# A change to a kernel

A Trainium2 kernel in raw Bass. Each change is traced through the code before it is run; then its result is given, and at the end why.

## The inputs

From the reference program:

~~~python
kernel_name = 'mk_seq_preln_d1_jaxref_r4_f49497'
_drawn_inputs = setup_inputs
def setup_inputs(seed: int=0):
    np.random.seed(seed)
    _w = jnp.asarray
    def _L0_attn_setup():
        import jax, jax.numpy as jnp
        import numpy as np
        D_MODEL = 512
        GN_EPS = 1e-05
        key = jax.random.key(seed)
        ks = jax.random.split(key, 6)
        B, T, D = (4, 512, D_MODEL)
        s = 1.0 / np.sqrt(D)
        return {'x': jax.random.normal(ks[0], (B, T, D), dtype=jnp.float32), 'Wr': jax.random.normal(ks[1], (D, D), dtype=jnp.float32) * s, 'Wk': jax.random.normal(ks[2], (D, D), dtype=jnp.float32) * s, 'Wv': jax.random.normal(ks[3], (D, D), dtype=jnp.float32) * s, 'Wo': jax.random.normal(ks[4], (D, D), dtype=jnp.float32) * s, 'decay': jnp.ones((D,), dtype=jnp.float32) * 0.99, 'gn_weight': jnp.ones((D,), dtype=jnp.float32), 'gn_bias': jnp.zeros((D,), dtype=jnp.float32)}
    _L0_attn_in = _L0_attn_setup()
    def _L0_ffn_setup():
        import jax, jax.numpy as jnp
        import numpy as np
        E = 64
        K = 4
        H = 512
        I = 384
        C = 64
        B, S = (1, 512)
        key = jax.random.key(seed)
        ks = jax.random.split(key, 8)
        sh = 1.0 / np.sqrt(H).astype(np.float32)
        si = 1.0 / np.sqrt(I).astype(np.float32)
        return {'x': jax.random.normal(ks[0], (B, S, H), jnp.float32), 'w_router': jax.random.normal(ks[1], (E, H), jnp.float32) * sh, 'w_gate': jax.random.normal(ks[2], (E, H, I), jnp.float32) * sh, 'w_up': jax.random.normal(ks[3], (E, H, I), jnp.float32) * sh, 'w_down': jax.random.normal(ks[4], (E, I, H), jnp.float32) * si, 'w_sh_gate': jax.random.normal(ks[5], (H, I), jnp.float32) * sh, 'w_sh_up': jax.random.normal(ks[6], (H, I), jnp.float32) * sh, 'w_sh_down': jax.random.normal(ks[7], (I, H), jnp.float32) * si}
    _L0_ffn_in = _L0_ffn_setup()
    _d = {'L0_attn_x': _L0_attn_in['x'], 'L0_attn_Wr': _L0_attn_in['Wr'], 'L0_attn_Wk': _L0_attn_in['Wk'], 'L0_attn_Wv': _L0_attn_in['Wv'], 'L0_attn_Wo': _L0_attn_in['Wo'], 'L0_attn_decay': _L0_attn_in['decay'], 'L0_attn_gn_weight': _L0_attn_in['gn_weight'], 'L0_attn_gn_bias': _L0_attn_in['gn_bias'], 'L0_ffn_w_router': _L0_ffn_in['w_router'], 'L0_ffn_w_gate': _L0_ffn_in['w_gate'], 'L0_ffn_w_up': _L0_ffn_in['w_up'], 'L0_ffn_w_down': _L0_ffn_in['w_down'], 'L0_ffn_w_sh_gate': _L0_ffn_in['w_sh_gate'], 'L0_ffn_w_sh_up': _L0_ffn_in['w_sh_up'], 'L0_ffn_w_sh_down': _L0_ffn_in['w_sh_down']}
    _x0 = _d['L0_attn_x']
    _d['L0_attn_x'] = jax.random.normal(jax.random.fold_in(jax.random.key(seed), 1), (2, 1024, 512), dtype=_x0.dtype)
    del _x0
    return _d
def setup_inputs(seed=0):
    import zlib
    import numpy as np
    out = dict(_drawn_inputs(seed))
    spreads = {'L0_attn_decay': (0.9900000095367432, 0.2),
     'L0_attn_gn_weight': (1.0, 0.2),
     'L0_attn_gn_bias': (0.0, 0.1)}
    factors = {}
    for name, (base, spread) in spreads.items():
        noise = np.random.default_rng([zlib.crc32(name.encode()), seed]).standard_normal(out[name].shape)
        drawn = base * np.exp(spread * noise) if base else spread * noise
        out[name] = jnp.asarray(drawn.astype(out[name].dtype))
    for name, factor in factors.items():
        out[name] = (out[name] * factor).astype(out[name].dtype)
    return out
~~~

## The kernel

This version passes the check below. Parts that the changes do not touch are left out, as marked.

~~~python
from contextlib import ExitStack
import concourse.bass as bass
from concourse import mybir
F32 = mybir.dt.float32
F32R = mybir.dt.float32r
U32 = mybir.dt.uint32
I32 = mybir.dt.int32
ALU = mybir.AluOpType
ACT = mybir.ActivationFunctionType
AX = mybir.AxisListType
P = 128
SEQS, T, D = 2, 1024, 512
TOKENS = SEQS * T
KC = D // P
TILES = T // P
HALF = 512
STEPS = KC * T // HALF
E, TOPK, I, C = 64, 4, 384, 64
IC = I // P
# ... lines 20 to 29 left out
def moe_block(nc, x, wr, wk, wv, wo, decay, gn_w, gn_b, w_router, w_gate, w_up, w_down,
# ... lines 31 to 33 left out
    with ExitStack() as ctx:
        def sem(name):
            return ctx.enter_context(nc.semaphore(name))
        def sem2(name):
            return [sem(f"{name}{u}") for u in range(2)]
        bank = [ctx.enter_context(nc.psum_tensor(f"bank{i}", [P, 512], F32)) for i in range(8)]
        ps_r, ps_k, ps_v, ps_t = bank[0:2], bank[2:4], bank[4:6], bank[6:8]
        ps_y, ps_l, ps_mean = [ps_r[0], ps_v[0], ps_r[1], ps_v[1]], ps_k, ps_k[1]
# ... lines 42 to 44 left out
        def room(size):
            at = top[0]
            top[0] += size
            return at
        def tile(name, shape, dt=F32, at=None):
            size = 4
            for n in shape[1:]:
                size *= n
            return nc.alloc_sbuf_tensor_at(name, shape, dt, offset=room((size + 31) // 32 * 32) if at is None else at)
# ... lines 54 to 59 left out
        gnw_sb, gnb_sb = tile("gnw_sb", [P, KC]), tile("gnb_sb", [P, KC])
        ramp = tile("ramp", [P, HALF])
        router_sb = tile("router_sb", [P, KC, E])
        wo_hi, wo_lo = tile("wo_hi", [P, KC, D], F32R), tile("wo_lo", [P, KC, D], F32R)
        row_w, row_b = tile("row_w", [P, D]), tile("row_b", [P, D])
        w_at = [room(2 * 3 * W * 4) for _ in range(2)]
        w_hi, w_lo = ([tile(f"{n}_{part}", [P, KC, D], F32R, at=w_at[0] + (3 * side + i) * 2 * K4)
                       for i, n in enumerate(("wr", "wv", "wk"))] for side, part in enumerate(("hi", "lo")))
        x_lo = [tile(f"x_lo{k}", [P, T], F32R, at=w_at[0] + 12 * K4 + k * K4) for k in range(KC)]
        ring_at = w_at[0] + 16 * K4
        RING = 4
        ring = [tile(f"ring{i}", [P, D], at=ring_at + i * 2048) for i in range(RING)]
        assert ring_at + RING * 2048 <= top[0]
        xhi_at = room(4 * K4)
        x_hi = tile("x_hi", [P, KC, T], F32R, at=xhi_at)
        scale_at, inv_at, out_at = room(4 * K4), room(4 * K4), room(8 * K4)
        scale, inv = tile("scale", [P, KC, T], at=scale_at), tile("inv", [P, KC, T], at=inv_at)
        out_hi, out_lo = (tile(f"out_{n}", [P, KC, T], F32R, at=out_at + i * 4 * K4) for i, n in enumerate(("hi", "lo")))
        raw = [tile(f"{n}_raw", [P, KC, D], at=out_at + i * 2 * K4) for i, n in enumerate(("wr", "wv", "wk", "wo"))]
        rx_at, vx_at, st_at = room(K4), room(K4), room(K4)
        r_sb = [tile(f"r_sb{u}", [P, HALF], at=rx_at + u * 2048) for u in range(2)]
        v_sb = [tile(f"v_sb{u}", [P, HALF], at=vx_at + u * 2048) for u in range(2)]
        state = [tile(f"state{u}", [P, HALF], at=st_at + u * 2048) for u in range(2)]
        carry = tile("carry", [P, KC])
        row = tile("row", [P, D], at=st_at)
        pos_i = tile("pos_i", [P, T], I32, at=st_at)
        xin_at, xn_at, xw_at = room(K4), room(K4), room(K4)
        xin = [tile(f"xin{u}", [P, D], at=xin_at + u * 2048) for u in range(2)]
        xn = [tile(f"xn{u}", [P, D], at=xn_at + u * 2048) for u in range(2)]
        kv = tile("kv", [P, HALF], at=xw_at)
        x2_second = tile("x2_second", [P, TILES, D], at=inv_at)
        x2 = [ring[n % RING] for n in range(TILES)] + [x2_second[:, n, :] for n in range(TILES)]
        xw_spots = [xw_at, xw_at + 2048, vx_at, vx_at + 2048]
        xw_ring = [tile(f"xw_ring{i}", [P, D], at=a) for i, a in enumerate(xw_spots)]
        xw = [xw_ring[n % 4] for n in range(TILES)] + [tile(f"xw{n}", [P, D], at=(xin_at if n < 2 else scale_at) + n * 2048) for n in range(TILES)]
        xwT_ring = [tile(f"xwT{i}", [P, KC, P], at=a) for i, a in enumerate((rx_at, rx_at + 2048, vx_at, vx_at + 2048))]
# ... lines 96 to 108 left out
        pick8 = tile("pick8", [P, TILES, 8])
        mask = tile("mask", [P, TILES, E], at=xn_at)
        wgt = tile("wgt", [P, TILES, E], at=xn_at + 2048)
        wsum = tile("wsum", [P, TILES, 1])
        key = tile("key", [P, HALF], at=xin_at)
        best = tile("best", [P, C])
        cand = tile("cand", [E, 3 * C])
        slots = tile("slots", [E, C], )
        bump = tile("bump", [E, C])
        tok2 = tile("tok2", [E, 2, C])
        idx = tile("idx", [P, E], U32)
        pair_idx = tile("pair_idx", [P, E // 2], U32)
        gidx = [tile(f"gidx{u}", [P, 1], U32) for u in range(2)]
        sidx = [tile(f"sidx{u}", [C, 1], U32) for u in range(2)]
        wcol = [tile(f"wcol{u}", [P, 1]) for u in range(2)]
        arena_end = top[0]
# ... lines 125 to 131 stand in the diff
        yA = [tile(f"yA{u}", [C, D]) for u in range(2)]
        yB = [tile(f"yB{u}", [C, D]) for u in range(2)]
        yS = tile("yS", [P, D])
        assert top[0] <= out_at
        w_at.append(out_at)
        assert out_at + 2 * 3 * W * 4 <= vx_at
        w_sb = [tile(f"w_sb{n}", [P, 2, 3, W], at=a) for n, a in enumerate(w_at)]
        xg = [tile(f"xg{u}", [P, ROW], at=xn_at + u * ROW * 4) for u in range(2)]
        assert xn_at + 2 * ROW * 4 <= xw_at + K4
        ctx.enter_context(nc.sbuf_tensor("arena", [P, (arena_end - nc.sbuf_base + 3) // 4], F32))
        def slot(r, u):
            return w_sb[(2 * r + u) % 3]
        def gate_up(r, u, e, which):
            return slot(r, u)[:, e, which, :].rearrange("p (c n) -> p c n", c=KC)
        def down(r, u, e):
            return slot(r, u)[:, e, 2, :].rearrange("p (c n) -> p c n", c=IC)
        sh_gu = [sh_sb[:, w, :].rearrange("p (c n) -> p c n", c=KC) for w in range(2)]
        sh_dn = sh_sb[:, 2, :].rearrange("p (c n) -> p c n", c=IC)
        def chunk(ap, c, n=KC):
            return ap.rearrange("p (m c) -> p c m", c=n)[:, c, :]
        def need(eng, s, v):
            if not isinstance(v, int) or v > 0:
                eng.wait_ge(s, v)
        dec_in, vectors_in = sem("dec_in"), sem("vectors_in")
        raw_in = [sem(f"raw_in{i}") for i in range(4)]
        router_in = sem("router_in")
        sh_full = sem("sh_full")
        ident_steps = sem("ident_steps")
        const_ready = sem("const_ready")
# ... lines 161 to 166 stand in the diff
        var_ready, rstd_ready = sem("var_ready"), sem("rstd_ready")
        shift_ready = sem("shift_ready")
        xn_ready = sem("xn_ready")
        xn_turned = sem("xn_turned")
        xhi_ready, xlo_ready = sem("xhi_ready"), sem("xlo_ready")
        inv_ready = sem("inv_ready")
        r_ready, k_ready, v_ready = sem("r_ready"), sem("k_ready"), sem("v_ready")
        sig_done, vcopy_done = sem("sig_done"), sem("vcopy_done")
        rscaled, vscaled = sem("rscaled"), sem("vscaled")
        kv_done, out_done = sem("kv_done"), sem("out_done")
        dve_seq = sem("dve_seq")
        pool_seq = sem("pool_seq")
        gpart_ready = sem("gpart_ready")
        gmean_ready = sem("gmean_ready")
        stat_done = sem("stat_done")
        outhi_done, outlo_done = sem("outhi_done"), sem("outlo_done")
# ... lines 183 to 185 left out
        x2_done, xw_ready = sem("x2_done"), sem("xw_ready")
        xw_turned, xwT_ready = sem("xw_turned"), sem("xwT_ready")
        logit_ready, logit_copied = sem("logit_ready"), sem("logit_copied")
        x2_stored, xw_stored, xwT_stored = ([sem(f"{n}{i}") for i in range(4)] for n in ("x2_stored", "xw_stored", "xwT_stored"))
# ... lines 190 to 215 left out
        class Steps:
            def __init__(self, eng, s):
                self.eng, self.s, self.base, self.n = eng, s, 0, 0
            def then(self, ins, apart=False):
                self.n += 1
                ins.then_inc(self.s, 1)
# ... lines 222 to 228 left out
        def _(sp):
            def load_x(n, place):
                dst, full, _ = place(n)
                sp.dma_start(dst[:, :], x[n * P:(n + 1) * P, :]).then_inc(full, 16)
            def wait(s, v):
                need(sp, s, v)
                if not isinstance(v, int):
                    sp.nop(nofuse=True)
            def load_matrix(j, r, u, k):
                wait((g_ready, u_ready, d_ready)[k][1 - u], j - 1 + u)
                m = j * 6 + (u * 3 + k)
                for n in range(2 * PIECES):
# ... lines 241 to 247 left out
                    sp.dma_start(slot(r, u)[:, e, k, cols], src[:, cols]).then_inc(w_full[n], 16)
            def load_shared_tile(j):
                wait(u_ready[2], j)
                sp.dma_start(xS[:, :, :].rearrange("p c t -> p (c t)"),
                             xt_dram[bass.ds(j, 1)].rearrange("a p n -> (a p) n")).then_inc(xS_full, 16)
            for n in range(2):
                load_x(n, xin_place)
            sp.dma_start(dec[:, 0, :], decay.rearrange("(p c) -> p c", c=KC)).then_inc(dec_in, 16)
            for n in range(2, 4):
                load_x(n, xin_place)
            for i, w in enumerate((wr, wv, wk)):
                sp.dma_start(raw[i][:, :, :], w.rearrange("(p c) n -> p c n", c=KC)).then_inc(raw_in[i], 16)
            sp.dma_start(gnw_sb[:, :], gn_w.rearrange("(p c) -> p c", c=KC)).then_inc(vectors_in, 16)
            sp.dma_start(gnb_sb[:, :], gn_b.rearrange("(p c) -> p c", c=KC)).then_inc(vectors_in, 16)
            sp.dma_start(raw[3][:, :, :], wo.rearrange("(p c) n -> p c n", c=KC)).then_inc(raw_in[3], 16)
            for n in range(4, 6):
                load_x(n, xin_place)
            sp.dma_start(router_sb[:, :, :], w_router.rearrange("(p c) n -> p c n", c=KC)).then_inc(router_in, 16)
            for n in range(6, TILES + 2):
                sp.wait_ge(xn_ready, n - 6 + 1 if n < TILES else n - TILES + 5)
                load_x(n, xin_place)
            sp.wait_ge(xn_ready, TILES)
            for n in range(RING):
                load_x(n, xc_place)
            for n in range(RING, TILES):
                sp.wait_ge(xn_ready, TILES + n - RING + 1)
                load_x(TILES + n - 2, xin_place)
                sp.wait_ge(x2_stored[n % RING], 16)
                sp.wait_ge(xw_ready, n - RING + 1)
                load_x(n, xc_place)
            for n in range(2 * TILES - 2, 2 * TILES):
                sp.wait_ge(xn_ready, n - 1)
                load_x(n, xin_place)
            sp.wait_ge(vscaled, 2 * STEPS)
            for n in range(TILES, 2 * TILES, 2):
# ... lines 283 to 299 stand in the diff
                    if k == 0:
                        load_shared_tile(j)
            def group(j, r, last=False):
                for k in range(3):
                    load_matrix(j, r, 1, k)
                if not last:
                    load_even_pair(j + 1, (r + 1) % 3)
            load_even_pair(1, 1)
            with sp.Fori(0, (GROUPS - 4) // 3) as i:
                for n in range(3):
                    group(i * 3 + (n + 1), (n + 1) % 3)
            for j in range(GROUPS - 3, GROUPS):
                group(j, j % 3, last=j == GROUPS - 1)
        @block.gpsimd
        def _(pool):
            seq = Steps(pool, pool_seq)
            pool.iota(pos_i[:, :], pattern=[[1, T]], base=0, channel_multiplier=0).then_inc(const_ready, 1)
            pool.memset(minus_half[:, :], -0.5)
            pool.memset(ident[:, :], 0.0).then_inc(ident_steps, 1)
            pool.wait_ge(ident_steps, 1)
            pool.affine_select(out=ident[:, :], in_=ident[:, :], compare_op=ALU.not_equal, fill=1.0,
                               base=0, pattern=[[-1, P]], channel_multiplier=1).then_inc(ident_steps, 1)
            norms = [0]
            def powers(count):
                for _ in range(count):
                    n = norms[0]
                    pool.wait_ge(var_ready, n + 1)
                    pool.tensor_tensor(rstd[n % 4][:, :], var_eps[n % 4][:, :], minus_half[:, :],
                                       ALU.pow).then_inc(rstd_ready, 1)
                    norms[0] += 1
# ... lines 330 to 339 stand in the diff
                    ins = pool.tensor_tensor(w_lo[i][:, c, :], raw[i][:, c, :], w_hi[i][:, c, :].bitcast(F32), ALU.subtract)
                ins.then_inc(lo_ready, 1)
            def scale_step(s):
                u, b, c = s % 2, s // STEPS, s % KC
                h = s % STEPS // KC
                t = slice(h * HALF, (h + 1) * HALF)
                pool.wait_ge(vcopy_done, s + 1)
                if b == 0:
                    pool.wait_ge(inv_ready, s + 1)
                pool.tensor_tensor(v_sb[u][:, :], v_sb[u][:, :], inv[:, c, t], ALU.mult).then_inc(vscaled, 1)
                pool.wait_ge(sig_done, s + 1)
                pool.tensor_tensor(r_sb[u][:, :], r_sb[u][:, :], scale[:, c, t], ALU.mult).then_inc(rscaled, 1)
            def out_low(s):
                u, c, h = s % 2, s % KC, s % STEPS // KC
                t = slice(h * HALF, (h + 1) * HALF)
                pool.wait_ge(outhi_done, s + 1)
                pool.tensor_tensor(out_lo[:, c, t], r_sb[u][:, :], out_hi[:, c, t].bitcast(F32),
                                   ALU.subtract).then_inc(outlo_done, 1)
# ... lines 358 to 371 left out
            def shift_x():
                u = norms[0] % 4
                powers(1)
# ... lines 375 to 380 left out
            for s in range(STEPS):
                scale_step(s)
                if s < 2:
                    powers(1)
# ... lines 385 to 392 left out
            powers(2)
            add_row(0)
            add_row(1)
            for i in range(TILES):
                powers(1)
# ... lines 398 to 411 left out
            powers(1)
            add_row(TILES)
            add_row(TILES + 1)
            for n in range(TILES, 2 * TILES):
                powers(1)
# ... lines 417 to 446 left out
            for i in range(4):
                pool.wait_ge(x2_stored[i], 16 * SEQS * TILES // 4)
                pool.wait_ge(xw_stored[i], 16 * SEQS * TILES // 4)
            pool.wait_ge(wgt_stored, 16 * SEQS)
# ... lines 451 to 466 left out
        def _(act):
            def turned_x(n):
                bank_n = n % 2 if n < TILES else 1
                act.wait_ge(xn_turned, n + 1)
                if n == TILES:
                    act.wait_ge(k_ready, STEPS)
                i = n % TILES
                act.activation(x_hi[:, :, i * P:(i + 1) * P], ps_t[bank_n][:, :].rearrange("p (c t) -> p c t", c=KC),
                               ACT.Copy).then_inc(xhi_ready, 1)
            def step(s):
                u = s % 2
                act.wait_ge(r_ready, s + 1)
                need(act, outlo_done, s - 1)
                need(act, stat_done, s - 1)
                if s == STEPS:
                    act.wait_ge(logit_ready, TILES)
                    for i in range(4):
                        act.wait_ge(xwT_stored[i], 16 * TILES // 4)
                act.activation(r_sb[u][:, :], ps_r[u][:, :], ACT.Sigmoid).then_inc(sig_done, 1)
                act.wait_ge(v_ready, s + 1)
                need(act, kv_done, s - 1)
                if s == STEPS:
                    act.wait_ge(xw_turned, TILES)
                    for i in range(4):
                        act.wait_ge(xw_stored[i], 16 * TILES // 4)
                act.activation(v_sb[u][:, :], ps_v[u][:, :], ACT.Copy).then_inc(vcopy_done, 1)
            def out_high(s):
# ... lines 494 to 500 stand in the diff
            def norm_x(n, m):
                u = (TILES + 2 + m) % 4
                act.wait_ge(shift_ready, n - TILES)
                act.wait_ge(xn_turned, n - 1)
                act.activation(xn[n % 2][:, :], xin_place(n)[0][:, :], ACT.Identity, scale=rstd[u][:, :],
                               bias=shift[u][:, :]).then_inc(xn_ready, 1)
            def turned_xw(n):
                b = n // TILES
                rows = slice(n * P, (n + 1) * P)
                act.wait_ge(x2_done, n + 1)
                act.dma_start(out[rows, :], x2[n][:, :]).then_inc(x2_stored[n % 4], 16)
                act.wait_ge(xw_ready, n + 1)
                act.dma_start(xw_dram[rows, 0:D], xw[n][:, :]).then_inc(xw_stored[n % 4], 16)
                act.wait_ge(xw_turned, n + 1)
                if n % TILES == 0:
                    act.wait_ge(outlo_done, (b + 1) * STEPS)
                last = n - (2 if n < TILES else 4)
                if 0 <= last and not TILES <= n < TILES + 4:
                    act.wait_ge(logit_ready, last + 1)
                    act.wait_ge(xwT_stored[last % 4], 16 * (last // 4 + 1))
                act.activation(xwT[n][:, :, :], ps_t[n % 2 if b else 0][:, :].rearrange("p (c t) -> p c t", c=KC),
                               ACT.Copy).then_inc(xwT_ready, 1)
                act.wait_ge(xwT_ready, n + 1)
                act.dma_start(xt_dram[n], xwT[n][:, :, :].rearrange("p c t -> p (c t)")).then_inc(xwT_stored[n % 4], 16)
# ... lines 525 to 530 stand in the diff
                turned_x(n)
                if n == 1:
                    act.wait_ge(setup, 2)
                    act.activation(dec[:, 3, :], dec[:, 2, :], ACT.Ln).then_inc(setup, 1)
                if n < 3:
                    act.wait_ge(raw_in[n], 16)
                    act.activation(w_hi[n][:, :, :], raw[n][:, :, :], ACT.Copy).then_inc(hi_ready, 1)
            act.wait_ge(setup, 3)
            act.wait_ge(const_ready, 1)
            for c in range(KC):
                act.activation(scale[:, c, :], pos_i[:, :], ACT.Exp, scale=dec[:, 3, c:c + 1]).then_inc(setup, 1)
# ... lines 542 to 558 stand in the diff
            out_high(STEPS - 1)
# ... lines 560 to 570 stand in the diff
                    out_high(s - 1)
                if s == STEPS + 1:
                    exponentials(0)
            out_high(2 * STEPS - 1)
            for n in range(TILES, 2 * TILES):
                turned_xw(n)
            exponentials(1)
            def turned_tokens(j, u):
                act.wait_ge(xg_turned[u], j + 1)
                need(act, u_ready[u], j)
                act.activation(xT[u][:, :, :], ps_xt[:, :].rearrange("p (c t) -> p c t", c=KC),
                               ACT.Copy).then_inc(xT_ready[u], 1)
            def silu(j, n, u):
                act.wait_ge(g_ready[n], j + 1)
                need(act, gu_ready[n], j)
                act.activation(sg[n][:, :], ps_g[u][:, 0:I], ACT.Silu).then_inc(sg_ready[n], 1)
            def group(j, last=False):
                def y_even(u):
                    act.wait_ge(d_ready[u], j + 1)
                    act.wait_ge(wcol_ready[u], j + 1)
                    need(act, added, (j - 1) * ADDS + (2 * u + 2) * ADD)
                    act.activation(yA[u][:, :], ps_d[0][0:C, :], ACT.Copy, scale=wcol[u][0:C, :]).then_inc(yA_ready[u], 1)
                if not isinstance(j, int) or j:
                    silu(j, 2, 1)
                silu(j, 0, 0)
                act.wait_ge(d_ready[2], j + 1)
                need(act, added, (j - 1) * ADDS + ADD)
                act.activation(yS[:, :], ps_d[1][:, :], ACT.Copy).then_inc(yS_ready, 1)
                y_even(0)
                if not last:
                    turned_tokens(j + 1, 0)
                silu(j, 1, 0)
# ... lines 603 to 608 stand in the diff
            group(0)
            with act.Fori(1, GROUPS - 1) as j:
                group(j)
            group(GROUPS - 1, last=True)
        @block.vector
        def _(dve):
            seq = Steps(dve, dve_seq)
            norms = [0, 0]
            def give_variance(var):
                dve.tensor_scalar(var_eps[norms[0] % 4][:, :], var, LN_EPS, None, ALU.add).then_inc(var_ready, 1)
                norms[0] += 1
            def take_power():
                norms[1] += 1
                dve.wait_ge(rstd_ready, norms[1])
                return rstd[(norms[1] - 1) % 4]
            def row_stats(src, shifted=False):
# ... lines 625 to 630 left out
            def normalise(src, dst):
                u = norms[1] % 4
                r = take_power()
                return dve.tensor_scalar(dst[:, :], src[:, :], mv[u][:, 0:1], r[:, :], ALU.subtract, ALU.mult)
            def x_stats(n):
                x_tile, full, value = xin_place(n)
                dve.wait_ge(full, value)
                row_stats(x_tile, shifted=n > TILES)
            def x_norm(n):
                need(dve, xn_turned, n - 1)
                normalise(xin_place(n)[0], xn[n % 2]).then_inc(xn_ready, 1)
            def x_low(n):
                bank_n = n % 2 if n < TILES else 1
                i = n % TILES
                dve.wait_ge(xhi_ready, n + 1)
                if n == TILES:
                    dve.wait_ge(k_ready, STEPS)
                for k in range(KC):
                    t = slice(i * P, (i + 1) * P)
                    ins = dve.tensor_tensor(x_lo[k][:, t], ps_t[bank_n][:, k * P:(k + 1) * P],
                                            x_hi[:, k, t].bitcast(F32), ALU.subtract)
                ins.then_inc(xlo_ready, 1)
# ... lines 653 to 656 left out
            def step(s):
# ... lines 658 to 660 left out
                dve.tensor_tensor(kv[:, :], ps_k[u][:, :], v_sb[u][:, :], ALU.mult).then_inc(kv_done, 1)
# ... lines 662 to 667 left out
                dve.tensor_tensor(r_sb[u][:, :], state[u][:, :], r_sb[u][:, :], ALU.mult).then_inc(out_done, 1)
                dve.wait_ge(out_done, s + 1)
# ... lines 670 to 674 left out
            def partition_variance(b):
# ... lines 676 to 678 left out
                seq.then(dve.tensor_tensor(gtmp[:, 1:2], gmv[:, 0:1], gtmp[:, 0:1], ALU.subtract))
# ... lines 680 to 684 left out
            def sequence_row(b):
                seq.then(dve.tensor_copy(grstd[:, :], take_power()[:, :]))
                seq.then(dve.tensor_tensor(grow[:, :], gtmp[:, 0:1], grstd[:, :], ALU.mult))
                if b == 0:
                    dve.wait_ge(rows_copied, 2)
                seq.then(dve.tensor_scalar(row[:, :], row_w[:, :], grow[:, :], None, ALU.mult))
                dve.tensor_tensor(row[:, :], row_b[:, :], row[:, :], ALU.subtract).then_inc(row_ready, 1)
# ... lines 692 to 698 left out
            def second_norm(n):
                if 4 <= n < TILES:
                    dve.wait_ge(xw_turned, n - 3)
                    dve.wait_ge(xw_stored[n % 4], 16)
# ... lines 703 to 706 left out
            def pick(b, h):
# ... lines 708 to 716 left out
                dve.tensor_tensor(wgt[:, tiles, :], logits[:, tiles, 0:E],
                                  top8[:, tiles, 0:1].to_broadcast([P, TILES // 2, E]), ALU.subtract).then_inc(diff_ready, 1)
# ... lines 719 to 736 left out
                    else:
                        dve.max(found, key[:, :]).then_inc(best_ready, 1)
                        dve.wait_ge(best_ready, b + 1)
            def weight_sums(b):
                dve.wait_ge(masked, b + 1)
                seq.then(dve.tensor_reduce(wsum[:, :, 0], wgt[:, :, :], AX.X, ALU.add))
                dve.reciprocal(wsum[:, :, :], wsum[:, :, :]).then_inc(sums_ready, 1)
            def gather_halves(b):
                seq.then(dve.tensor_scalar(cand[:, C:2 * C], best[0:E, :], -float(b * T), None, ALU.add))
                dve.wait_ge(best_moved, b + 1)
                seq.then(dve.tensor_scalar(cand[:, 2 * C:], ps_t[1][0:E, 0:C], -float(b * T), None, ALU.add))
            def merge_rounds(src, dst, rounds):
                for k in rounds:
                    found = dst[:, 8 * k:8 * k + 8]
                    seq.then(dve.max(found, src))
                    if k < C // 8 - 1:
# ... lines 753 to 772 stand in the diff
            for s in range(STEPS):
                if s + 1 < STEPS:
                    invert(s + 1)
                if s in (1, 2):
                    for c in (2 * s - 2, 2 * s - 1):
                        dve.wait_ge(wo_hi_ready, c + 1)
                        dve.scalar_tensor_tensor(out=wo_lo[:, c, :], in0=raw[3][:, c, :], scalar=gnw_sb[:, c:c + 1],
                                                 in1=wo_hi[:, c, :].bitcast(F32), op0=ALU.mult,
                                                 op1=ALU.subtract).then_inc(wo_lo_ready, 1)
                step(s)
                for n in turned_after(s):
                    x_low(n)
                if s < 2:
                    x_stats(6 + s)
                    x_norm(6 + s)
            partition_mean(0)
            x_stats(TILES)
            partition_variance(0)
            x_norm(TILES)
            sequence_variance(0)
            sequence_row(0)
            x_low(TILES)
            residual(0)
            x_stats(TILES + 1)
            for i in range(TILES):
                second_norm(i)
                if i + 1 < TILES:
                    norms[1] += 1
# ... lines 801 to 809 stand in the diff
            for s in range(STEPS, 2 * STEPS):
                step(s)
                if s == STEPS:
                    pick(0, 0)
                    pick(0, 1)
                elif s == STEPS + 1:
                    make_keys(0)
                    best_rounds(0, range(2))
                elif s == STEPS + 2:
                    best_rounds(0, range(2, 5))
                elif s == STEPS + 3:
                    weight_sums(0)
                    best_rounds(0, range(5, 8))
                elif s == STEPS + 5:
                    gather_halves(0)
                    merge_rounds(cand[:, C:], cand, range(4))
# ... lines 826 to 849 left out
            seq.then(dve.tensor_tensor(slots[:, :], slots[:, :], bump[:, :], ALU.subtract))
# ... lines 851 to 881 left out
                y_odd(0)
                gated(j, 1, 0)
                turn_copy(1, ps_ht)
                y_odd(1)
            group(0)
            with dve.Fori(1, GROUPS) as j:
                group(j)
        @block.tensor
        def _(pe):
            def turn_x(n):
                pe.wait_ge(xn_ready, n + 1)
                need(pe, xlo_ready, n - 1 if n < TILES else n)
                bank_n = n % 2 if n < TILES else 1
                for c in range(KC):
                    ins = pe.transpose(ps_t[bank_n][:, c * P:(c + 1) * P], chunk(xn[n % 2][:, :], c), ident[:, :])
                ins.then_inc(xn_turned, 1)
# ... lines 898 to 904 stand in the diff
                    ins.then_inc(rows_ready, 1)
# ... lines 906 to 913 stand in the diff
                if s % STEPS in (0, KC):
                    pe.wait_ge(xlo_ready, s // STEPS * TILES + (h + 1) * TILES // 2)
# ... lines 916 to 923 stand in the diff
                        parts += [(hi, x_hi[:, k, t]), (hi, x_lo[k][:, t]), (lo, x_hi[:, k, t])]
                    for n, (w, xp) in enumerate(parts):
                        ins = pe.matmul(ps[u][:, :], w, xp, start=(n == 0), stop=(n == len(parts) - 1))
                    ins.then_inc(ready, 1)
            def average(b, n):
                pe.wait_ge(gpart_ready, 2 * b + n + 1)
                pe.matmul(ps_mean[:, n:n + 1], mean_mat[:, :], gmv[:, 0:1] if n == 0 else gtmp[:, 2:3],
                          start=True, stop=True).then_inc(gmean_ready, 1)
            def project(n):
                i, b = n % TILES, n // TILES
                if i in (0, 4):
                    pe.wait_ge(outlo_done, b * STEPS + (KC if i == 0 else STEPS))
                if i < 4:
                    pe.wait_ge((sig_done, vcopy_done)[i % 2], (b + 1) * STEPS - 1 + i // 2)
                if i >= 4:
                    pe.wait_ge(x2_done, n - 3)
                parts = []
                for c in range(KC):
                    hi, lo = out_hi[:, c, i * P:(i + 1) * P], out_lo[:, c, i * P:(i + 1) * P]
                    parts += [(hi, wo_hi[:, c, :]), (hi, wo_lo[:, c, :]), (lo, wo_hi[:, c, :])]
                for m, (o, w) in enumerate(parts):
                    ins = pe.matmul(ps_y[n % 4][:, :], o, w, start=(m == 0), stop=(m == len(parts) - 1))
                ins.then_inc(y_ready, 1)
            def turn_xw(n):
# ... lines 948 to 956 left out
                for c in range(KC):
                    ins = pe.transpose(ps_t[bank_n][:, c * P:(c + 1) * P], chunk(xw[n][:, :], c), ident[:, :])
                ins.then_inc(xw_turned, 1)
            def router(n):
# ... lines 961 to 965 left out
                for c in range(KC):
                    ins = pe.matmul(ps_l[n % 2][:, 0:E], xwT[n][:, c, :], router_sb[:, c, :],
                                    start=(c == 0), stop=(c == KC - 1))
                ins.then_inc(logit_ready, 1)
            def turn_masks(b):
                pe.wait_ge(xlo_ready, 2 * TILES)
                pe.wait_ge(xwT_ready, (b + 1) * TILES)
                for h in range(2):
                    pe.wait_ge(mask_ready, 2 * b + h + 1)
                    for i in range(TILES // 2):
                        ins = pe.matmul(ps_t[0][h * E:(h + 1) * E, i * P:(i + 1) * P], mask[:, h * (TILES // 2) + i, :],
                                        ident[:, :], start=True, stop=True)
                    ins.then_inc(mask_turned, 1)
            def move_best(b):
                pe.wait_ge(best_ready, b + 1)
                pe.matmul(ps_t[1][0:E, 0:C], ident[:, E:P], best[:, :], start=True, stop=True).then_inc(best_moved, 1)
# ... lines 982 to 990 stand in the diff
            pe.wait_ge(const_ready, 2)
            def first_projections(b):
                project(b * TILES)
                project(b * TILES + 1)
                average(b, 0)
                average(b, 1)
                if b == 0:
                    turn_x(TILES)
                project(b * TILES + 2)
                project(b * TILES + 3)
# ... lines 1001 to 1013 stand in the diff
                if s == STEPS + 1:
                    turn_masks(0)
                if s == STEPS + 4:
                    move_best(0)
            first_projections(1)
            for i in range(TILES, 2 * TILES):
                if i + 4 < 2 * TILES:
                    project(i + 4)
                if i > TILES:
                    router(i - 1)
                turn_xw(i)
            router(2 * TILES - 1)
            def shared_gate_and_up(j):
                pe.wait_ge(xS_full, 16 * (j + 1))
                for w, (ps, ready) in enumerate(((ps_g[1], g_ready[2]), (ps_u[1], u_ready[2]))):
                    need(pe, (sg_ready, gu_ready)[w][2], j)
                    for c in range(KC):
                        ins = pe.matmul(ps[:, 0:I], xS[:, c, :], sh_gu[w][:, c, :],
                                        start=(c == 0), stop=(c == KC - 1))
                    ins.then_inc(ready, 1)
# ... lines 1034 to 1040 left out
            def turn_tokens(j, u):
# ... lines 1042 to 1046 left out
                for c in range(KC):
                    ins = pe.transpose(ps_xt[:, c * P:(c + 1) * P], chunk(xg[u][:, 0:D], c), ident[:, :])
                ins.then_inc(xg_turned[u], 1)
            def group(j, r, last=False):
# ... lines 1051 to 1053 left out
                def gate_and_up(u):
                    pe.wait_ge(xT_ready[u], j + 1)
                    for w, (ps, ready) in enumerate(((ps_g[0], g_ready[u]), (ps_u[0], u_ready[u]))):
                        weights_in(j, u, w)
                        need(pe, (sg_ready, gu_ready)[w][1 - u], j + u)
                        for c in range(KC):
                            for e in range(2):
                                ins = pe.matmul(ps[e * C:(e + 1) * C, 0:I], xT[u][:, c, e * C:(e + 1) * C],
                                                gate_up(r, u, e, w)[:, c, :], start=(c == 0), stop=(c == KC - 1))
                        ins.then_inc(ready, 1)
                def turn_gated(n, dst):
# ... lines 1065 to 1071 left out
                    for c in range(IC):
                        ins = pe.transpose(dst[:, c * P:(c + 1) * P], chunk(gu[n][:, :], c, IC), ident[:, :])
                    ins.then_inc(gu_turned[n], 1)
                def down_pair(u):
# ... lines 1076 to 1079 left out
                    for c in range(IC):
                        for e in range(2):
                            ins = pe.matmul(ps_d[0][e * C:(e + 1) * C, :], guT[u][:, c, e * C:(e + 1) * C],
                                            down(r, u, e)[:, c, :], start=(c == 0), stop=(c == IC - 1))
                    ins.then_inc(d_ready[u], 1)
                def down_shared():
                    pe.wait_ge(guT_ready[2], j + 1)
                    need(pe, yS_ready, j)
                    for c in range(IC):
                        ins = pe.matmul(ps_d[1][:, :], guT[2][:, c, :], sh_dn[:, c, :],
                                        start=(c == 0), stop=(c == IC - 1))
                    ins.then_inc(d_ready[2], 1)
# ... lines 1092 to 1138 left out
~~~

## The check

Each version is built for the chip and then run in the instruction-level simulator with its race detector on. The run must end, and the outputs must be finite and agree with the reference within bounds. A version can fail by a data race, a semaphore race, a deadlock, NaN or inf, wrong values, a read of memory that it has not written, or a refusal by the build. The simulator fills memory that was never written with NaN and refuses most reads of bytes that still belong to an earlier tile. The race detector takes semaphore waits and drains, with what follows from them, as order. Queue order serves between TensorE's matmuls and transposes, except in the row-tile case below; on another engine it does not order a compute instruction's write after an earlier compute instruction's read, whatever the distance. It also counts as data races, when nothing orders them, two engines on one PSUM bank and 32-partition quadrant, reads included; two matmuls from different row tiles of one tiling mode into one bank and quadrant; and two Pool instructions in which different Q7 cores both read or both write the same 16 partitions, the cores being counted from each operand's start partition. A wait on an engine's compute instruction covers its earlier compute instructions. Most reads of SBUF or PSUM bytes last written under another tensor's name are refused, padding included.

## Change 1, to the kernel above

~~~diff
--- before.py
+++ after.py
@@ -125,7 +125,7 @@
         top[0] = xhi_at
         sh_sb = tile("sh_sb", [P, 3, W])
         xT = [tile(f"xT{u}", [P, KC, P]) for u in range(2)]
-        xS = tile("xS", [P, KC, P])
+        xS = tile("xS", [P, KC, P], at=st_at + 2048)
         sg = [tile(f"sg{n}", [P, I]) for n in range(3)]
         gu = [tile(f"gu{n}", [P, I]) for n in range(3)]
         guT = [tile(f"guT{n}", [P, IC, P]) for n in range(3)]
@@ -161,6 +161,7 @@
         setup = sem("setup")
         power_ready, inv_made = sem("power_ready"), sem("inv_made")
         hi_ready, lo_ready = sem("hi_ready"), sem("lo_ready")
+        v_lo_ready = sem("v_lo_ready")
         wo_hi_ready, wo_lo_ready = sem("wo_hi_ready"), sem("wo_lo_ready")
         rows_ready, rows_copied = sem("rows_ready"), sem("rows_copied")
         xin_full, ring_full = sem2("xin_full"), [sem(f"ring_full{i}") for i in range(RING)]
@@ -283,17 +284,18 @@
                 sp.dma_start(x2_second[:, n - TILES:n - TILES + 2, :],
                              x[n * P:(n + 2) * P, :].rearrange("(a p) m -> p a m", p=P)).then_inc(xc_place(n)[1], 16)
             sp.wait_ge(k_ready, 2 * STEPS)
+            sp.wait_ge(out_done, 2 * STEPS)
             for k in range(3):
                 load_matrix(0, 0, 0, k)
             for k, w in enumerate((sh_gate, sh_up, sh_down)):
                 sp.dma_start(sh_sb[:, k, :], w.rearrange("(p c) n -> p (c n)", p=P)).then_inc(sh_full, 16)
+            load_shared_tile(0)
             for k in range(3):
                 load_matrix(0, 0, 1, k)
             sp.wait_ge(y_ready, 2 * TILES)
             sp.wait_ge(logit_ready, 2 * TILES)
             for i in range(4):
                 sp.wait_ge(xwT_stored[i], 16 * SEQS * TILES // 4)
-            load_shared_tile(0)
             def load_even_pair(j, r):
                 for k in range(3):
                     load_matrix(j, r, 0, k)
@@ -330,10 +332,10 @@
             powers(1)
             pool.memset(mean_mat[:, :], 1.0 / P)
             pool.memset(ones[:, :], 1.0).then_inc(const_ready, 1)
-            powers(1)
-            for i in range(3):
+            powers(3)
+            for i in (0, 2):
                 for c in range(KC):
-                    if (i, c) in ((0, 0), (0, 2), (1, 0), (2, 0)):
+                    if i == 2 and c in (0, 2):
                         powers(1)
                     if c == 0:
                         pool.wait_ge(hi_ready, i + 1)
@@ -494,7 +496,8 @@
                 u, c, h = s % 2, s % KC, s % STEPS // KC
                 act.wait_ge(out_done, s + 1)
                 if s == 0:
-                    act.wait_ge(lo_ready, 3)
+                    act.wait_ge(lo_ready, 2)
+                    act.wait_ge(v_lo_ready, 1)
                 if s == STEPS:
                     act.wait_ge(y_ready, TILES)
                 act.activation(out_hi[:, c, h * HALF:(h + 1) * HALF], r_sb[u][:, :], ACT.Copy).then_inc(outhi_done, 1)
@@ -525,6 +528,15 @@
             def exponentials(b):
                 act.wait_ge(diff_ready, 2 * (b + 1))
                 act.activation(wgt[:, :, :], wgt[:, :, :], ACT.Exp).then_inc(exp_done, 1)
+            def output_weights():
+                act.wait_ge(rows_ready, 1)
+                act.activation(row_w[:, :], ps_v[1][:, :], ACT.Copy).then_inc(rows_copied, 1)
+                act.wait_ge(rows_ready, 2)
+                act.activation(row_b[:, :], ps_k[1][:, :], ACT.Copy).then_inc(rows_copied, 1)
+                act.wait_ge(vectors_in, 16 * 2)
+                act.wait_ge(raw_in[3], 16)
+                for c in range(KC):
+                    act.activation(wo_hi[:, c, :], raw[3][:, c, :], ACT.Copy, scale=gnw_sb[:, c:c + 1]).then_inc(wo_hi_ready, 1)
             act.wait_ge(dec_in, 16)
             act.activation(dec[:, 1, :], dec[:, 0, :], ACT.Sigmoid).then_inc(setup, 1)
             for n in range(4):
@@ -542,17 +554,11 @@
             for c in range(KC):
                 act.wait_ge(power_ready, c + 1)
                 act.activation(inv[:, c, :], inv[:, c, :], ACT.Exp).then_inc(inv_made, 1)
-            act.wait_ge(rows_ready, 1)
-            act.activation(row_w[:, :], ps_r[1][:, :], ACT.Copy).then_inc(rows_copied, 1)
-            act.wait_ge(rows_ready, 2)
-            act.activation(row_b[:, :], ps_v[1][:, :], ACT.Copy).then_inc(rows_copied, 1)
-            act.wait_ge(vectors_in, 16 * 2)
-            act.wait_ge(raw_in[3], 16)
-            for c in range(KC):
-                act.activation(wo_hi[:, c, :], raw[3][:, c, :], ACT.Copy, scale=gnw_sb[:, c:c + 1]).then_inc(wo_hi_ready, 1)
             for s in range(STEPS):
                 step(s)
-                if s:
+                if s == 0:
+                    output_weights()
+                else:
                     out_high(s - 1)
                 for n in turned_after(s):
                     turned_x(n)
@@ -560,11 +566,11 @@
             turned_x(TILES)
             norm_x(TILES + 1, 1)
             for i in range(TILES):
-                if i + 1 < TILES:
-                    turned_x(TILES + 1 + i)
                 turned_xw(i)
                 if i + 2 < TILES:
                     norm_x(TILES + 2 + i, 3 + 2 * i)
+                if i + 1 < TILES:
+                    turned_x(TILES + 1 + i)
             for s in range(STEPS, 2 * STEPS):
                 step(s)
                 if s > STEPS:
@@ -603,6 +609,8 @@
                 if not last:
                     turned_tokens(j + 1, 1)
                 y_even(1)
+            for i in range(4):
+                act.wait_ge(xw_stored[i], 16 * SEQS * TILES // 4)
             silu(0, 2, 1)
             for u in range(2):
                 turned_tokens(0, u)
@@ -753,20 +761,29 @@
                         seq.then(dve.match_replace(src, found, src, -1.0))
             dve.wait_ge(ident_steps, 1)
             x_stats(0)
-            for n in range(1, 6):
+            for n in range(1, 4):
                 x_stats(n)
                 x_norm(n - 1)
                 if n == 1:
                     dve.wait_ge(setup, 1)
                     dve.tensor_scalar(dec[:, 2, :], dec[:, 1, :], 1e-7, None, ALU.max).then_inc(setup, 1)
-                if n >= 2:
+                else:
                     x_low(n - 2)
+            x_norm(3)
+            x_low(2)
             dve.wait_ge(setup, 3)
             seq.then(dve.tensor_scalar(dec[:, 4, :], dec[:, 3, :], -1.0, None, ALU.mult))
             for c in range(KC):
                 dve.tensor_scalar(inv[:, c, :], pos_i[:, :], dec[:, 4, c:c + 1], 30.0,
                                   ALU.mult, ALU.min).then_inc(power_ready, 1)
-            x_norm(5)
+            x_low(3)
+            dve.wait_ge(hi_ready, 2)
+            for c in range(KC):
+                ins = dve.tensor_tensor(w_lo[1][:, c, :], raw[1][:, c, :], w_hi[1][:, c, :].bitcast(F32), ALU.subtract)
+            ins.then_inc(v_lo_ready, 1)
+            for n in (4, 5):
+                x_stats(n)
+                x_norm(n)
             dve.wait_ge(inv_made, KC)
             invert(0)
             dve.wait_ge(const_ready, 2)
@@ -801,9 +818,10 @@
                     residual(i + 1)
                     if i + 2 < TILES:
                         x_stats(TILES + 2 + i)
-                    x_low(TILES + 1 + i)
                 if i >= 1:
                     take_logits(i - 1)
+                if i + 1 < TILES:
+                    x_low(TILES + 1 + i)
             take_logits(TILES - 1)
             dve.wait_ge(const_ready, 3)
             seq.then(dve.tensor_scalar(ramp[E:P, :], ramp[E:P, :], -float(HALF), None, ALU.add))
@@ -898,7 +916,7 @@
             def output_rows():
                 pe.wait_ge(vectors_in, 16 * 2)
                 pe.wait_ge(raw_in[3], 16)
-                for ps, vector in ((ps_r[1], gnw_sb), (ps_v[1], gnb_sb)):
+                for ps, vector in ((ps_v[1], gnw_sb), (ps_k[1], gnb_sb)):
                     for c in range(KC):
                         ins = pe.matmul(ps[:, :], vector[:, c:c + 1].to_broadcast([P, P]), raw[3][:, c, :],
                                         start=(c == 0), stop=(c == KC - 1))
@@ -906,8 +924,6 @@
             def step(s):
                 u, c, h = s % 2, s % KC, s % STEPS // KC
                 t = slice(h * HALF, (h + 1) * HALF)
-                if s == 1:
-                    pe.wait_ge(rows_copied, 2)
                 if s == STEPS:
                     pe.wait_ge(x2_done, TILES)
                     pe.wait_ge(logit_copied, TILES)
@@ -916,8 +932,10 @@
                 for i, (ps, free, ready) in enumerate(((ps_r, sig_done, r_ready), (ps_v, vcopy_done, v_ready),
                                                        (ps_k, kv_done, k_ready))):
                     if s == 0:
-                        pe.wait_ge(lo_ready, i + 1)
+                        pe.wait_ge((lo_ready, v_lo_ready, lo_ready)[i], (1, 1, 2)[i])
                     need(pe, free, s - 1)
+                    if s == 1 and i:
+                        pe.wait_ge(rows_copied, i)
                     parts = []
                     for k in range(KC):
                         hi, lo = chunk(w_hi[i][:, k, :], c), chunk(w_lo[i][:, k, :], c)
@@ -982,9 +1000,10 @@
             pe.wait_ge(ident_steps, 2)
             for n in range(4):
                 turn_x(n)
-            output_rows()
             for s in range(STEPS):
                 step(s)
+                if s == 0:
+                    output_rows()
                 for n in turned_after(s):
                     turn_x(n)
             pe.wait_ge(wo_lo_ready, KC)
@@ -1001,13 +1020,13 @@
             first_projections(0)
             pe.wait_ge(router_in, 16)
             for i in range(TILES):
-                if i + 1 < TILES:
-                    turn_x(TILES + 1 + i)
                 if i + 4 < TILES:
                     project(i + 4)
                 if i:
                     router(i - 1)
                 turn_xw(i)
+                if i + 1 < TILES:
+                    turn_x(TILES + 1 + i)
             router(TILES - 1)
             for s in range(STEPS, 2 * STEPS):
                 step(s)
~~~

### Trace

1. The hunks in order.
- H1: `xS` moves to `at=st_at + 2048`, the bytes of `state[1]`; later tiles of the arena shift down by 2048 bytes.
- H2: new semaphore `v_lo_ready`.
- H3: SP gains `wait_ge(out_done, 2 * STEPS)`; `load_shared_tile(0)` moves ahead of the waits on `y_ready`, `logit_ready`, `xwT_stored`.
- H4: Pool runs `powers(3)`, makes `w_lo` only for i in (0, 2), with powers at (2,0), (2,2).
- H5: `out_high(0)` waits for `lo_ready` 2 and `v_lo_ready` 1.
- H6, H7: `output_weights()` runs after ACT `step(0)` and reads `ps_v[1]`, `ps_k[1]`.
- H8: `turned_x(TILES + 1 + i)` moves to the end of the trip.
- H9: ACT waits on `xw_stored` before `silu(0, 2, 1)`.
- H10: DVE prologue reordered; DVE writes `w_lo[1]`.
- H11: `x_low(TILES + 1 + i)` moves after `take_logits`.
- H12 to H15: `output_rows()` targets `ps_v[1]`, `ps_k[1]`, runs after PE `step(0)`; new waits in `step`.
- H16: `turn_x(TILES + 1 + i)` moves after `turn_xw(i)`.

2. Constants. KC = 4, TILES = 8, STEPS = 4·1024/512 = 8. `K4` is left out; `x_lo[k]` is [P, 1024] fp32 at stride `K4`, which fits 4096. The number of `xt_dram` tiles written is 16, one per `turned_xw(n)`, and `xwT_stored[i]` ends at 16·16/4 = 64.

3. H3, the DRAM read. `load_shared_tile(0)` does `wait(u_ready[2], 0)`, which `need` skips since v = 0, then reads `xt_dram[bass.ds(0, 1)]`. The writer is ACT's `act.dma_start(xt_dram[n], xwT[n]...).then_inc(xwT_stored[n % 4], 16)` with n = 0. The direct wait on `xwT_stored` now comes after the load. Does anything else order it? ACT `step(STEPS)` holds `act.wait_ge(xwT_stored[i], 16 * TILES // 4)`, value 32, for all i, before the sigmoid that increments `sig_done` to 9. At that point only tiles 0 to 7 were issued, two per semaphore, so 32 covers tile 0. PE `step(10)` does `need(pe, sig_done, 9)`, and its later `k_ready` increments follow; SP waits for `k_ready` 16. The chain `xwT_stored` → ACT → `sig_done` → PE → `k_ready` → SP orders the read after the write.

4. H1/H3, the SBUF write. `xS` is 4·128·4 = 2048 bytes at `st_at + 2048`, exactly `state[1]`; `row` takes `st_at` to `st_at + 2048` only, so `sequence_row(1)` does not touch it. The last reader of `state[1]` printed is step 15 (u = 1): `dve.tensor_tensor(r_sb[u], state[u], r_sb[u], ALU.mult).then_inc(out_done, 1)`, the 16th increment. SP's new `wait_ge(out_done, 16)` precedes the DMA. Lines 670 to 674 after it are left out; a later read of `state[u]` there is not shown. `carry` is the question: a copy of the state tail would stand in lines 662 to 667 or 670 to 674, and the printed lines do not decide it. `pos_i` covers both halves but is read only in the prologue, before any `state` write. PE reads `xS` after `wait_ge(xS_full, 16 * (j + 1))`, under the same name.

5. H1, the shifted arena. With W = 4·384 = 1536, `sh_sb` is 18432 bytes, `xT` 4096. `x_hi` spans 16384 from `xhi_at`, `scale` 16384 to 32768, `inv`/`x2_second` 32768 to 49152. Before: `xS` 22528, `sg` 24576. After: `sg` 22528 to 27136, `gu` to 31744, `guT` to 36352, `yA` to 40448, `yB` to 44544, `yS` to 46592. `sg[2]` sits at 25600 to 27136. The second-batch `xw{n}` tiles lie at `scale_at + n * 2048` for n ≥ 2, that is 20480 upward. This explains why `xS` had to move: at 22528 it covered `xw{3}`. Now `sg[2]` covers `xw{4}` and `xw{5}`, read by the `xw_dram` stores. H9 makes ACT wait for `xw_stored[i]` ≥ 64 before `silu(0, 2, 1)`. The PE reads of `xw` are covered because ACT waited on `xw_turned` 16 in `turned_xw(15)`. Earlier, PE's `xS_full` carried the store order; `g_ready[2]` no longer does, and H9 replaces it. Writers of `gu`, `guT`, `yS` follow `sg_ready` from that silu. `sh_sb` reaches 18432, below `xw{2}` at 20480, as before.

6. Early shared matmuls. `shared_gate_and_up(0)` follows `router(15)` in PE order. The banks `ps_g`, `ps_u` are defined in lines 42 to 44, left out, as are the waits at its call. The old load followed `logit_ready` 16, which is PE's own earlier work, and `xwT_stored`, implying ACT's read of `ps_t` ended; `router(15)` needs `xwT[15]`, so that read has ended too.

7. H4/H10, power counts. Old Pool: 1 + 1 + 4 = 6. New: 1 + 3 + 2 = 6. DVE gives variances 0 to 3, takes 4 powers by `x_norm(3)`; Pool has these before any `w_lo` work. Pool then makes `w_lo[0]` (`lo_ready` 1), waits for `var_ready` 5 at (2,0). DVE reaches `x_stats(4)` after `x_low(3)` (`xhi_ready` 4) and `hi_ready` 2, both from ACT's first loop, which needs only `xn_turned` 4 and `setup` 2. `x_norm(4)` needs `xn_turned` 3 and power 5; `x_stats(5)` gives variance 6 for (2,2). Then `lo_ready` 2. The chain has no cycle. `x_low(0..3)` give `xlo_ready` 4, which PE `step(0)` needs. `power_ready` comes before the `inv` Exp on ACT.

8. `w_lo[1]` on DVE. Inputs `raw[1]` and `w_hi[1]` are SBUF from partition 0; `hi_ready` 2 follows ACT's `raw_in[1]` wait. DVE already writes F32R outputs in `x_low`. PE waits (`lo_ready` 1, `v_lo_ready` 1, `lo_ready` 2) match i = 0, 1, 2. `out_hi` overwrites `raw[0..1]`; H5 waits for both readers.

9. H6/H12 to H15, banks. PE: `step(0)` fills banks 0, 4, 2; `output_rows()` fills `ps_v[1]` (bank 5), `ps_k[1]` (bank 3). ACT copies them after `rows_ready` 1 and 2. PE `step(1)` writes `ps_v[1]` after `rows_copied` 1 and `ps_k[1]` after `rows_copied` 2. DVE reads `ps_k[1]` only after step 1's k. ACT `step(0)` needs only `r_ready`, `v_ready` 1, so `output_weights()` is reached. `raw[3]` lies under `out_lo`; `out_low(0)` follows `out_high(0)`, after `out_done` 1 and after the `wo_hi` copies and `rows_ready` 2 on ACT. Chunk 0, half 0 of `out_lo` lies in `raw[2]`'s bytes, and the `wo_lo` reads at s = 1, 2 are unchanged.

10. H8/H11/H16, trip i. PE: `turn_xw(i)` to `ps_t[0]`, then `turn_x(9 + i)` to `ps_t[1]`, needing `xn_ready` 10 + i and `xlo_ready` 9 + i. Trip 0: `norm_x(9, 1)` and `x_low(8)` precede the loops. ACT: `turned_xw(0)`, `norm_x(10)` needs `xn_turned` 9, met by `turn_x(8)`, then `turned_x(9)`. Trip 3: `turn_x(12)` needs `norm_x(12)` from ACT trip 2 and `x_low(11)` from DVE trip 2. DVE trip 3 runs `take_logits(2)`, needing `router(2)` from PE trip 3, which precedes `turn_xw(3)` and needs `turned_xw(2)`. `project(i + 4)` needs `x2_done` i + 1, given in DVE trip i − 1. Trip 6 is the last with `turn_x(15)`. Every wait points backward. `x_low(n)` still waits on `xhi_ready`, keeping ACT and DVE apart on bank 7.

11. No fault appears in the printed lines. The riskiest new access is the early DMA into `xS` over `state[1]`, closed by `sp.wait_ge(out_done, 2 * STEPS)`, with its read of `xt_dram[0]` closed through `step(STEPS)`'s `xwT_stored` wait. A data race from left-out lines remains possible. The version is expected to pass.

Verdict before the run: it passes the check (chance of passing: 66 in 100).

### Result

The version passed the check.

## Why change 1 passed

A near version failed with a data race:

~~~text
RaceCondition: Single-core race (core 0)
WRITE(sg2_168) without proper synchronization with prior op READ(xw4_108) that updates xw_stored0 to 64, but this WRITE only waited on xw_stored0 >= 48. The prior op is SDMA packets on HWDGE queue of Activation (qActDynamicHW) engines 0,1,2,3,4,5,6,7,8,9,10,11,12,13,14,15 (#37 on engine 0).
Prior Instruction I-1865 : ACT DMACopy wait:S[xw_ready]>=13 out=[dt.float32@xw_dram_set+884736:[[576, 128], [1, 512]]] in=[dt.float32@xw4_108_set:[[512, 128], [1, 512]]] queue=qActDynamicHW mode=Copy oob_is_err=True cce_op=AluOpType.bypass single_packet=False ant_dge_precooked=True  update:S[xw_stored0]+=16
[cut]
~~~

From that version to this one:

~~~diff
--- before.py
+++ after.py
@@ -610,4 +610,6 @@
                     turned_tokens(j + 1, 1)
                 y_even(1)
+            for i in range(4):
+                act.wait_ge(xw_stored[i], 16 * SEQS * TILES // 4)
             silu(0, 2, 1)
             for u in range(2):
~~~

The riskiest place is the shifted arena. With `xS` moved to `st_at + 2048`, `sg[2]` starts 2048 bytes lower: after `sh_sb` 18432, two `xT` 4096 and two `sg` 3072 it spans 25600 to 27136 from `xhi_at` (W = 1536, since `gate_up` cuts W into `KC` = 4 chunks of `I` = 384 columns). `xw4` lies at `scale_at + 4 * 2048`, 24576 to 26624, so they overlap. Before the shift `sg[2]` spanned 27648 to 29184 and covered `xw5` and `xw6`, so the shift changed which stores it meets, not whether it meets any.

ACT stores that tile (n = 12) with `act.dma_start(xw_dram[rows, 0:D], xw[n][:, :]).then_inc(xw_stored[n % 4], 16)`, the fourth increment of `xw_stored0`: 64. The message names this pair: the write of `sg2` had only `xw_stored0 >= 48`. Earlier, `load_shared_tile(0)` followed the waits on `xwT_stored` at 64, which likely carried the order through `xS_full` and `g_ready[2]`; the change moved the load ahead of them.

The rule comes from the message and from the Trainium skill, "DMA: Bandwidth & Descriptors": completion is not first-in first-out per issuing engine, and only the full semaphore count shows a DMA done. Issuing the store on ACT does not order a later ACT write. The added `act.wait_ge(xw_stored[i], 16 * SEQS * TILES // 4)`, 64 on all four semaphores, stands before `silu(0, 2, 1)` and covers all 16 stores. Behaviour on the chip: not run.

The trace in hindsight. Step 5 decided it: the overlap of `sg[2]` with `xw4` and `xw5`, closed by the wait at 64. Step 11 ranked the `xS` DMA above it; the near run failed on `sg[2]`. Step 10 is false in "in DVE trip i − 1": for i = 0, `x2_done` 1 comes from `residual(0)`, before the loop. Step 7 is false in "needs only `xn_turned` 4 and `setup` 2": that loop also waits on `raw_in[n]`, which SP fills without a wait, so no cycle follows. W and `K4` are left out, but the printed lines fix them: W as above, and `K4` = 4096 from the size of `x_hi` and the assert on `ring_at`. Step 5 rested on the old order through `xS_full`, which no run shown proves; steps 4, 6 and 10 rested on left-out lines. The pass settles, for the checker, the doubts about late reads of `state[1]` and the `ps_g`, `ps_u` banks.

To carry over. When a tile leaves a bump-allocated arena or a load moves ahead of its waits, recompute which old tiles each shifted tile now covers. Where a DMA still reads such a tile, check that something orders the first new write after that DMA, such as a wait for its full semaphore count, even on the issuing engine.
